# A change to a kernel

A Trainium2 kernel in raw Bass. Each change is traced through the code before it is run; then its result is given, and at the end why.

## The kernel

This version passes the check below. Parts that the changes do not touch are left out, as marked.

~~~python
from collections import deque
from contextlib import ExitStack
import concourse.bass as bass
from concourse import mybir
F32 = mybir.dt.float32
F16 = mybir.dt.float16
I32 = mybir.dt.int32
U8 = mybir.dt.uint8
ALU = mybir.AluOpType
ACT = mybir.ActivationFunctionType
AX = mybir.AxisListType
P = 128
G = 512
KH = 4
H = 512
QUAD = 4
UNIT = 8
RING = 6
# ... lines 19 to 22 left out
LANES = 2
LANE = 4
# ... lines 25 to 28 left out
ROW_SLOTS = 3
BANKS = 5
COUNT_BANKS = 3
# ... lines 32 to 42 stand in the diff
        self.seq_len, self.top_k = seq_len, top_k
        self.users, self.items, self.hidden = users, items, hidden
        self.low_seq = seq_len - P
        self.chunks = -(-items // P)
        self.pairs = self.chunks // 2
        self.groups = users // G
        self.blocks = users // P
        self.quads = G // QUAD
        self.units = G // UNIT
        self.width = next(n for n in range(512, 0, -1) if items % n == 0)
        self.strips = items // self.width
# ... lines 54 to 56 left out
        assert self.groups == 4 and self.rounds * SLOT == top_k
        assert self.items + self.copies - 1 <= self.chunks * P
        self.place_batches()
    def quads_by(self, i, half=1):
# ... lines 61 to 63 left out
    def place_batches(self):
# ... lines 65 to 74 left out
        done = 0
# ... lines 76 to 97 left out
def pooling_program(nc, pl, ids, ret_ids, emb, w_rec_t, b_rec, w_gate_t, b_gate, proj_t, proj_b,
                    emb_parts, pool_dram, ret_dram, out):
    NQ, NP, NG, NB, K = pl.chunks, pl.pairs, pl.groups, pl.blocks, pl.top_k
    NS, W = pl.strips, pl.width
    GROUP_BLOCKS = G // P
# ... lines 103 to 106 left out
        return sum(1 for turn, j in STEPS if turn <= t)
    def group_of_step(t, j):
        return j // GROUP_BLOCKS if t < NS else t // NS + 1
    with ExitStack() as scope:
        def sem(name):
            return scope.enter_context(nc.semaphore(name))
        def sb(name, shape, dt):
            return scope.enter_context(nc.sbuf_tensor(name, shape, dt))
        counts = sb("counts", [P, 2 * NQ * G], U8)
        ring = sb("ring", [P, RING * 2 * 2 * H], F16)
        mid = sb("mid", [P, STAGE * 4096 + CVT * 2048], U8)
        keys = sb("keys", [P, 12288 + 2 * 8 * NQ * 2 * 2], U8)
        row_hots_t = sb("row_hots", [P, 2 * 8 * P * 2], F16)
# ... lines 120 to 124 left out
        ones_f = sb("ones_f", [P, P], F32)
        identity = sb("identity", [P, P], F32)
        b_rec_t = sb("b_rec_t", [P, KH], F32)
        b_gate_t = sb("b_gate_t", [P, KH], F32)
        norm = sb("norm", [P, NORM], F32)
        small = sb("small", [P, 4], F32)
        expo = sb("expo", [P, 1], I32)
# ... lines 132 to 134 left out
        strip_sq = sb("strip_sq", [P, NS], F32)
        strip_scale = sb("strip_scale", [P, NS], F32)
        strip_unscale = sb("strip_unscale", [P, NS], F32)
        out_scale = sb("out_scale", [P, 2, 2], F32)
        def part_of(tile, at, bytes_, dt):
            return tile[:, at:at + bytes_].bitcast(dt)
        counts_v = counts[:].rearrange("p (t c u) -> p t c u", t=2, c=NQ)
        ring_v = ring[:].rearrange("p (s c t h) -> p s c t h", s=RING, c=2, t=2)
        stage = part_of(mid, 0, STAGE * 4096, F32).rearrange("p (s c h) -> p s c h", s=STAGE, c=2)
        cvt = part_of(mid, STAGE * 4096, CVT * 2048, F16).rearrange("p (s c u) -> p s c u", s=CVT, c=2)
        pool_out = part_of(mid, 0, 8192, F32).rearrange("p (m u) -> p m u", m=KH)
        raw = part_of(keys, 0, 4096, I32)
        chunk_of = part_of(keys, 4096, 4096, F32)
        clamped = part_of(keys, 4096, 4096, I32)
        row_key = part_of(keys, 8192, 2048, F16)
# ... lines 150 to 155 stand in the diff
        scratch_at = side + 3 * NORM_CHUNKS * H * 4
        wrapped = part_of(counts, scratch_at, NB * K * 4, F32)
        chunk_i = part_of(counts, scratch_at + NB * K * 4, NB * K * 4, I32)
# ... lines 159 to 170 stand in the diff
        parts_at = side + 2 * SW * 4
        strip_parts = part_of(counts, parts_at, 2 * 2 * SW * 2, F16).rearrange("p (s t k w) -> p s t k w", s=2, t=2, k=KH)
        square_junk = part_of(counts, parts_at, 2 * SW * 4, F32).rearrange("p (s k w) -> p s k w", s=2, k=KH)
        bias_at = parts_at + 2 * 2 * SW * 2
        bias = part_of(counts, bias_at, 2 * W * 4, F32).rearrange("p (s w) -> p s w", s=2)
        strip_pairs = -(-(2 * SW * 4) // (2 * G))
        bias_pairs = -(-(bias_at + 2 * W * 4 - side) // (2 * G))
# ... lines 178 to 180 left out
        slots.append(part_of(mid, 8192, 4096, F32).rearrange("p (a h) -> p a h", a=SLOT))
        slots += [part_of(counts, slots_at + 4096 * a, 4096, F32).rearrange("p (a h) -> p a h", a=SLOT) for a in range(3)]
        assert slots_at + 3 * 4096 <= 2 * NQ * G
        rows = ring[:, 0:ROW_SLOTS * ROWS * W * 2].bitcast(F32).rearrange("p (s v w) -> p s v w", s=ROW_SLOTS, v=ROWS)
        fused = [part_of(area, 0, 2 * KH * 2 * G * 2, F16).rearrange("p (t k u) -> p t k u", t=2, k=KH)
                 for area in (keys, mid)]
        pooled_ps = scope.enter_context(nc.psum_tensor("pooled_ps", [P, KH, 512], F32))
        count_ps = scope.enter_context(nc.psum_tensor("count_ps", [P, COUNT_BANKS, 512], F32))
        spare_ps = scope.enter_context(nc.psum_tensor("spare_ps", [P, 512], F32))
        dense_ps = [count_ps[:, 0], count_ps[:, 1]]
# ... lines 191 to 223 left out
        biases_in = sem("biases_in")
        rec_in = sem("rec_in")
        gate_in = sem("gate_in")
        pool_in = sem("pool_in")
# ... lines 228 to 233 stand in the diff
        fused_summed = sem("fused_summed")
        fused_scaled = sem("fused_scaled")
        fused_high = sem("fused_high")
        fused_low = sem("fused_low")
# ... lines 238 to 241 left out
        strip_scaled = sem("strip_scaled")
# ... lines 243 to 247 left out
        def wait_pair(eng, p):
            g, i = divmod(p, NP)
            if i == NP - 1:
                eng.wait_ge(pooled_done, KH * (g + 1))
# ... lines 252 to 274 left out
        def _(sp):
            def load_ids(g):
                if g > 0:
                    sp.wait_ge(ids_ready, g)
                sp.dma_start(raw, ids[:, g]).then_inc(ids_in, 16)
            def load_stage(i):
                sp.dma_start(stage[:, i % STAGE], table[:, 2 * i:2 * i + 2]).then_inc(stage_in[i % STAGE], 16)
            def store_parts(i):
                sp.wait_ge(low_made, i + 1)
                sp.dma_start(parts[:, 2 * i:2 * i + 2], ring_v[:, i % RING]).then_inc(ring_stored[i % RING], 16)
            def load_parts(p):
                i = p % NP
                wait_pair(sp, p - RING)
                if p - RING < NP:
                    sp.wait_ge(ring_stored[p % RING], 16 * ((p - RING) // RING + 1))
                sp.wait_ge(ring_stored[i % RING], 16 * (i // RING + 1))
                sp.dma_start(ring_v[:, p % RING], parts[:, 2 * i:2 * i + 2]).then_inc(ring_in[p % RING], 16)
            def store_pool(g):
                sp.wait_ge(pooled_moved, KH * (g + 1))
                sp.dma_start(pool_dram[g], pool_out).then_inc(pool_stored, 16)
# ... lines 295 to 301 stand in the diff
                if t >= 2:
                    sp.wait_ge(strip_low, t - 1)
                sp.dma_start(strip[:, t % 2], proj[:, :, c * W:(c + 1) * W]).then_inc(strip_in[t % 2], 16)
            def load_bias(t):
                c = t % NS
                if t >= 2:
                    sp.wait_ge(logits_moved, ended(t - 2))
                sp.dma_start(bias[:, t % 2], proj_b.rearrange("(a n) -> a n", a=1)[:, c * W:(c + 1) * W]
                             .broadcast_to((P, W))).then_inc(bias_in[t % 2], 16)
            load_ids(0)
            sp.dma_start(ret_rows[:], ret_ids).then_inc(ret_ids_in, 16)
            sp.dma_start(b_rec_t[:], b_rec).then_inc(biases_in, 16)
            sp.dma_start(b_gate_t[:], b_gate).then_inc(biases_in, 16)
            for n in range(NORM):
                if n >= 3:
                    sp.wait_ge(norm_squared, n - 2)
# ... lines 318 to 329 left out
            for g in range(1, NG):
                for i in range(NP):
                    load_parts(g * NP + i)
                    if i == 12:
                        store_pool(g - 1)
# ... lines 335 to 347 stand in the diff
                            load_strip(0)
                            load_strip(1)
            sp.wait_ge(cvt_made, (NG - 1) * NP + bias_pairs)
            load_bias(0)
            load_pool(2)
            store_pool(NG - 1)
# ... lines 354 to 360 stand in the diff
        @block0.gpsimd
        def _(pool):
            source = emb.rearrange("p (c h) -> (p c) h", h=H)
            def column(block, n):
                return bass.IndirectOffsetOnAxis(ret_rows[:, block * K + n:block * K + n + 1], 0)
            def gather_batch(block, r):
                group = pl.group_of[block, r]
                event = pl.freed_by[block, r]
                if event is not None:
                    kind = event[0]
                    if kind == "low":
                        pool.wait_ge(low_made, NP)
                    elif kind == "cvt":
                        pool.wait_ge(cvt_made, NG * NP)
# ... lines 375 to 388 left out
            def gather_lane(block, turn):
                lane = block if block < LANES else 0
                for n in range(turn * LANE, min(turn * LANE + LANE, K)):
                    a = n % LANE
                    to, landed = gathered[:, lane * LANE + a], sum_in[lane][a]
                    if turn == 0:
                        pool.indirect_dma_start(to, None, source, column(block, n)).then_inc(landed, 16)
                    else:
                        pool.wait_ge(landed, lane_landed(block, a) - 16 * len(range(a, K, LANE)) + 16 * turn)
                        pool.indirect_dma_start(to, None, source, column(block, n), compute_op=ALU.add).then_inc(landed, 16)
# ... lines 399 to 415 left out
            def load_ret(g):
                assert stored >= 4 * g + 4
                for block in range(4 * g, 4 * g + 4):
                    wait_ret_stored(pool, block)
# ... lines 420 to 426 stand in the diff
                if index == 3:
                    store_lane(0)
# ... lines 429 to 459 left out
        def _(dve):
# ... lines 461 to 489 left out
            def split_low(i):
                dve.wait_ge(high_made, i + 1)
                dve.scalar_tensor_tensor(ring_v[:, i % RING, :, 1, :], stage[:, i % STAGE], small[:, 1:2],
                                         ring_v[:, i % RING, :, 0, :], ALU.mult, ALU.subtract).then_inc(low_made, 1)
# ... lines 494 to 502 left out
            def move_pooled(g):
                if g > 0:
                    dve.wait_ge(pool_stored, 16 * g)
                for m in range(KH):
                    dve.wait_ge(pooled_done, KH * g + m + 1)
                    dve.tensor_tensor(pool_out[:, m], pooled_ps[:, m], recip[:], ALU.mult).then_inc(pooled_moved, 1)
            def finish_lane(block):
                at = (block if block < LANES else 0) * LANE
                for a in range(LANE):
                    dve.wait_ge(sum_in[at // LANE][a], lane_landed(block, a))
                dve.tensor_tensor(gathered[:, at:at + 2], gathered[:, at:at + 2], gathered[:, at + 2:at + 4], ALU.add)
                dve.drain()
                dve.tensor_tensor(gathered[:, at], gathered[:, at], gathered[:, at + 1], ALU.add).then_inc(lane_made, 1)
# ... lines 516 to 527 left out
            def mix(g):
                dve.wait_ge(dense_moved, 12 * (g + 1))
# ... lines 530 to 533 left out
                dve.drain().then_inc(gate_used, 1)
                dve.tensor_tensor(user_t, user_t, ret_t, ALU.add).then_inc(fused_made, 1)
            def scale_fused(g):
# ... lines 537 to 540 left out
                dve.drain().then_inc(fused_scaled, 1)
            def fused_part(g, part):
                return fused[g // 2][:, part, :, (g % 2) * G:(g % 2 + 1) * G]
            def low_fused(g):
                dve.wait_ge(fused_high, g + 1)
                dve.scalar_tensor_tensor(fused_part(g, 1), user_t, fused_scale[:, g:g + 1], fused_part(g, 0),
                                         ALU.mult, ALU.subtract).then_inc(fused_low, 1)
            def scale_strip(c):
                dve.wait_ge(strip_summed, c + 1)
                dve.drain()
                scale_from_squares(dve, spare_ps[:, c % 2:c % 2 + 1], expo[:], strip_scale[:, c:c + 1],
                                   strip_unscale[:, c:c + 1])
                dve.drain().then_inc(strip_scaled, 1)
            def low_strip(t):
                c = t % NS
                dve.wait_ge(strip_high, t + 1)
                dve.scalar_tensor_tensor(strip_parts[:, t % 2, 1], strip[:, t % 2], strip_scale[:, c:c + 1],
                                         strip_parts[:, t % 2, 0], ALU.mult, ALU.subtract).then_inc(strip_low, 1)
            def scale_out(t):
                c = t % NS
                first, last = (0, 2) if t < NS else (t // NS + 1, t // NS + 2)
# ... lines 562 to 574 stand in the diff
            dve.tensor_scalar(last_row_i, last_row_i, pl.copies - 1, None, ALU.bitwise_and)
            dve.drain()
            dve.tensor_scalar(last_row, last_row_i, float(pl.items - 1), None, ALU.add)
# ... lines 578 to 580 left out
            def make_ret_rows(first, last):
                at = slice(first * K, last * K)
                dve.tensor_scalar(wrapped[:, at], ret_rows[:, at], 0.0, float(pl.items), ALU.is_lt, ALU.mult)
                dve.drain()
                dve.tensor_tensor(wrapped[:, at], wrapped[:, at], ret_rows[:, at], ALU.add)
                dve.drain()
                dve.tensor_scalar(ret_rows[:, at], wrapped[:, at], 0.0, last_row, ALU.max, ALU.min)
# ... lines 588 to 611 left out
            for g in range(NG):
# ... lines 613 to 616 left out
                for i in range(NP):
# ... lines 618 to 623 left out
                    if g + 1 < NG:
# ... lines 625 to 627 left out
                    if g == 0 and i + 3 < NP:
                        split_low(i + 3)
                    before = adds_by_pass(g, i - 1) if i > 0 else adds_by_pass(g - 1, NP - 1)
# ... lines 631 to 637 stand in the diff
                            low_strip(0)
                if g + 2 < NG:
                    prepare_ids(g + 2)
                    make_hots((g + 2) * pl.units)
                    make_hots((g + 2) * pl.units + 1)
            move_pooled(NG - 1)
# ... lines 644 to 646 left out
            for n, (t, j) in enumerate(STEPS):
# ... lines 648 to 653 left out
                dve.scalar_tensor_tensor(rows[:, r % ROW_SLOTS, v], logit_ps[n % BANKS][:, 0:W],
                                         out_scale[:, t % 2, j // GROUP_BLOCKS:j // GROUP_BLOCKS + 1], bias[:, t % 2],
                                         ALU.mult, ALU.add).then_inc(logits_moved, 1)
                if j == 1 and t + 1 < NS:
                    scale_strip(t + 1)
                if j == (3 if t < NS else 1) and t + 1 < TURNS:
                    low_strip(t + 1)
                    if (t + 1) % NS > 0:
                        scale_out(t + 1)
# ... lines 663 to 669 stand in the diff
                    dve.drain()
        @block0.scalar
        def _(act):
            def move_quad(q):
                g, k = divmod(q, pl.quads)
                act.wait_ge(quad_counted, q + 1)
                act.activation(counts_v[:, g % 2, :, k * QUAD:(k + 1) * QUAD],
                               count_ps[:, q % COUNT_BANKS, 0:QUAD * NQ].rearrange("p (u c) -> p c u", u=QUAD),
                               ACT.Copy).then_inc(quad_moved, 1)
            def square_norm(n):
                act.wait_ge(norm_in[n % 3], 16 * (n // 3 + 1))
                act.activation(norm_stage[:, n % 3], norm_stage[:, n % 3], ACT.Square, accum_out=norm[:, n:n + 1])\
                    .then_inc(norm_squared, 1)
            def split_high(i):
# ... lines 684 to 687 left out
                act.activation(ring_v[:, i % RING, :, 0, :], stage[:, i % STAGE], ACT.Copy, scale=small[:, 1:2])\
                    .then_inc(high_made, 1)
            def widen(p):
                g, i = divmod(p, NP)
                if i == 0:
                    act.wait_ge(quad_moved, (g + 1) * pl.quads)
# ... lines 694 to 716 stand in the diff
            def high_fused(g):
                act.wait_ge(fused_scaled, g + 1)
                if g == 0:
                    act.wait_ge(quad_counted, NG * pl.quads)
                    act.wait_ge(present_counted, NG)
                if g == 2:
                    act.wait_ge(pool_stored, 16 * NG)
# ... lines 724 to 737 stand in the diff
                if c >= 2:
                    act.wait_ge(logits_made, ended(c - 2))
                act.activation(square_junk[:, c % 2], strip[:, c % 2], ACT.Square, accum_out=strip_sq[:, c:c + 1])\
                    .then_inc(strip_squared, 1)
            def high_strip(t):
                c = t % NS
                act.wait_ge(strip_in[t % 2], 16 * (t // 2 + 1))
                act.wait_ge(strip_scaled, c + 1)
                if t >= 2:
                    act.wait_ge(logits_made, ended(t - 2))
                act.activation(strip_parts[:, t % 2, 0], strip[:, t % 2], ACT.Copy, scale=strip_scale[:, c:c + 1])\
                    .then_inc(strip_high, 1)
            def store_rows(r):
                t, j = STEPS[r * ROWS]
                c = t % NS
                first = group_of_step(t, j) * GROUP_BLOCKS
# ... lines 754 to 771 left out
            for g in range(NG):
                moved = 0
                for i in range(NP):
# ... lines 775 to 777 left out
                    if g + 1 < NG:
# ... lines 779 to 781 left out
                        if g == 0 and i + 3 < NP:
                            split_high(i + 3)
                        if i == NP - 1:
# ... lines 785 to 791 stand in the diff
                            act.wait_ge(cvt_made, NP * (NG - 1) + i)
                            high_strip(0)
# ... lines 794 to 800 stand in the diff
                    store_rows(n // ROWS - 1)
            store_rows(LAST // ROWS - 1)
# ... lines 803 to 805 left out
        def _(pe):
            def count_present(g):
# ... lines 808 to 810 left out
                asked = present[:].rearrange("p (k t v) -> p k t v", t=2, v=2)
                for part in range(2):
                    last = pe.matmul(spare_ps[:].rearrange("p (k v) -> p k v", v=2), ones_h[:], asked[:, :, part, :],
                                     start=(part == 0), stop=(part == 1))
                last.then_inc(present_counted, 1)
            def count_quad(q):
# ... lines 817 to 820 left out
                for u in range(QUAD):
                    pair, v = divmod(q % 2 * QUAD + u, 2)
                    to = count_ps[:, q % COUNT_BANKS, u * NQ:(u + 1) * NQ]
                    for part in range(2):
                        last = pe.matmul(to, row_hots[:, slot, pair * 2 + part, :, v],
                                         chunk_hots[:, slot, pair * 2 + part, :, v],
                                         start=(part == 0), stop=(part == 1))
                last.then_inc(quad_counted, 1)
            def pool_half(g, i, half):
# ... lines 830 to 836 left out
                for m in range(half * KH // 2, (half + 1) * KH // 2):
                    if i == 0 and g > 0:
                        pe.wait_ge(pooled_moved, KH * (g - 1) + m + 1)
                    for c in range(2):
                        for part in range(2):
                            last = pe.matmul(pooled_ps[:, m], ring_v[:, p % RING, c, part, m * P:(m + 1) * P],
                                             cvt[:, p % CVT, c], start=(i == 0 and c == 0 and part == 0),
                                             stop=(i == NP - 1 and c == 1 and part == 1))
                    if i == NP - 1:
# ... lines 846 to 895 stand in the diff
            def make_logits(n):
                t, j = STEPS[n]
# ... lines 898 to 900 left out
                if j % GROUP_BLOCKS == 0:
                    pe.wait_ge(fused_low, g + 1)
                if n == 0:
                    pe.wait_ge(pooled_moved, KH * NG)
# ... lines 905 to 907 left out
                for k in range(KH):
                    for at, (f, w) in enumerate(((0, 0), (0, 1), (1, 0))):
                        last = pe.matmul(logit_ps[n % BANKS][:, 0:W], fused[g // 2][:, f, k, at_user:at_user + P],
                                         strip_parts[:, t % 2, w, k, :],
                                         start=(k == 0 and at == 0), stop=(k == KH - 1 and at == 2))
                last.then_inc(logits_made, 1)
            pe.wait_ge(consts_made, 1)
            count_present(0)
            for q in range(pl.quads):
                count_quad(q)
                if q == 108:
                    pe.wait_ge(norm_squared, NORM)
                    pe.matmul(pooled_ps[:, 0, 0:NORM], ones_f[:], norm[:], start=True, stop=True)\
                        .then_inc(norm_summed, 1)
            for g in range(NG):
                counted = 0
                for i in range(NP):
                    if g == 0 and i == 0:
                        pe.wait_ge(scale_made, 1)
                    if g + 1 < NG and i == 10:
                        count_present(g + 1)
                    for half in range(2):
                        while g + 1 < NG and counted < pl.quads_by(i, half):
                            count_quad((g + 1) * pl.quads + counted)
# ... lines 932 to 945 stand in the diff
    dve.tensor_scalar(expo, expo, float(EXP_BIAS + 2), None, ALU.add)
    dve.drain()
    dve.tensor_scalar(expo, expo, 1, None, ALU.logical_shift_right)
    dve.drain()
    dve.tensor_scalar(expo, expo, -1.0, float(2 * EXP_BIAS + F16_TOP + 1), ALU.mult, ALU.add)
    dve.drain()
    dve.tensor_scalar(expo, expo, float(2 * EXP_BIAS - 1), None, ALU.min)
    dve.drain()
    dve.tensor_scalar(scale.bitcast(I32), expo, 23, None, ALU.logical_shift_left)
    dve.drain()
    dve.tensor_scalar(expo, expo, -1.0, float(2 * EXP_BIAS), ALU.mult, ALU.add)
    dve.drain()
    dve.tensor_scalar(unscale.bitcast(I32), expo, 23, None, ALU.logical_shift_left)
def kernel(r_sequence_ids, r_retrieved_indices, L0_rec_item_embeddings, L0_rec_W_rec, L0_rec_b_rec,
# ... lines 960 to 965 left out
    items, hidden = table.shape
# ... lines 967 to 993 left out
~~~

## The check

Each version is built for the chip and then run in the instruction-level simulator with its race detector on. The run must end, and the outputs must be finite and agree with the reference within bounds. A version can fail by a data race, a semaphore race, a deadlock, NaN or inf, wrong values, a read of memory that it has not written, or a refusal by the build. The simulator fills memory that was never written with NaN and refuses most reads of bytes that still belong to an earlier tile.

## Change 1, to the kernel above

~~~diff
--- before.py
+++ after.py
@@ -32,11 +32,23 @@
 ABSENT = 512.0
 F16_TOP = 14
 EXP_BIAS = 127
-PIECES_PASS = {0: (7, 8, 9, 10, 11, 12, 13, 14, 15, 16, 17, 18), 1: (28, 29, 30, 31, 33, 34, 35, 36, 37, 38, 39, 40)}
-PIECES_LOGITS = {2: (100, 102, 104, 106, 112, 113, 114, 115, 117, 119, 121, 123),
-                 3: (160, 162, 164, 166, 256, 257, 258, 259, 261, 263, 265, 267)}
-MIX_PASS, SUM_PASS, LOW_PASS = {0: 20, 1: 42}, {0: 23, 1: 45}, {0: 24, 1: 46}
-MIX_LOGITS, SUM_LOGITS, LOW_LOGITS = {2: 125, 3: 270}, {2: 130, 3: 275}, {2: 132, 3: 277}
+USER, TURN, GATE = range(3)
+FIRST_TURN = [(kind, m) for kind in (TURN, USER, GATE) for m in range(KH)]
+FIRST_USER = [(kind, m) for kind in (USER, TURN, GATE) for m in range(KH)]
+ORDER = {0: FIRST_TURN, 1: FIRST_TURN, 2: FIRST_USER, 3: FIRST_USER}
+PASS = {
+    0: dict(pool=10, pieces=(8, 9, 10, 11, 12, 13, 14, 15, 21, 22, 23, 24), square=16, sum=17, high=18, low=19,
+            mix=26, fsum=28, flow=29),
+    1: dict(pool=32, pieces=(33, 33, 34, 34, 35, 35, 36, 36, 42, 43, 44, 45), square=37, sum=38, high=39, low=40,
+            mix=46, fsum=48, flow=48),
+}
+LOGITS = {
+    2: dict(pool=96, pieces=(100, 102, 104, 106, 112, 113, 114, 115, 124, 126, 128, 130), square=117, sum=119, high=120,
+            low=122, mix=132, fsum=137, flow=139),
+    3: dict(pool=150, pieces=(152, 154, 156, 158, 256, 257, 258, 259, 268, 270, 272, 274), square=261, sum=263, high=264,
+            low=266, mix=276, fsum=281, flow=283),
+}
+WEIGHTS = dict(square=(3, 4), sum=5, high=(6, 7), low=(6, 7))
 ADDS_PASS = (0, 26, 52, 126)
 class Plan:
     def __init__(self, seq_len, top_k, users, items, hidden):
@@ -150,6 +162,7 @@
         chunk_key = part_of(keys, 10240, 2048, F16)
         chunk_hots = part_of(keys, 12288, 2 * 8 * NQ * 4, F16).rearrange("p (s k c v) -> p s k c v", s=2, k=8, v=2)
         row_hots = row_hots_t[:].rearrange("p (s k c v) -> p s k c v", s=2, k=8, v=2)
+        ret_high_t = sb("ret_high_part", [P, KH * G], F16)
         present = sb("present", [P, 2 * G], F16)
         side = 2 * NQ * G // 2
         norm_stage = part_of(counts, side, 3 * NORM_CHUNKS * H * 4, F32).rearrange("p (s n) -> p s n", s=3)
@@ -159,12 +172,27 @@
         columns_i = part_of(counts, scratch_at + 2 * NB * K * 4, P * 4, I32)
         last_row_i = part_of(counts, scratch_at + 2 * NB * K * 4 + P * 4, 4, I32)
         last_row = part_of(counts, scratch_at + 2 * NB * K * 4 + P * 4 + 4, 4, F32)
-        w_rec = part_of(counts, 0, 8192, F32).rearrange("p (k n) -> p k n", k=KH)
-        w_gate = part_of(counts, 8192, 16384, F32).rearrange("p (k n) -> p k n", k=2 * KH)
-        pool_t = part_of(counts, 24576, 8192, F32).rearrange("p (k u) -> p k u", k=KH)
-        gate_t = pool_t
+        w_rec = part_of(counts, 0, 8192, F16).rearrange("p (t k n) -> p t k n", t=2, k=KH)
+        w_gate = part_of(counts, 8192, 16384, F16).rearrange("p (t k n) -> p t k n", t=2, k=2 * KH)
+        pool_t = part_of(counts, 32768, 8192, F32).rearrange("p (k u) -> p k u", k=KH)
+        gate_t = row_hots_t[:].bitcast(F32).rearrange("p (k u) -> p k u", k=KH)
         user_t = part_of(counts, 32768, 8192, F32).rearrange("p (k u) -> p k u", k=KH)
         ret_t = part_of(counts, 40960, 8192, F32).rearrange("p (k u) -> p k u", k=KH)
+        user_parts = part_of(counts, 24576, 8192, F16).rearrange("p (t k u) -> p t k u", t=2, k=KH)
+        pool_parts = user_parts
+        user_junk = part_of(counts, 24576, 8192, F32).rearrange("p (k u) -> p k u", k=KH)
+        ret_high = ret_high_t[:].rearrange("p (k u) -> p k u", k=KH)
+        ret_low = [present[:].rearrange("p (k u) -> p k u", k=KH // 2),
+                   part_of(keys, 16384, 2048, F16).rearrange("p (k u) -> p k u", k=KH // 2)]
+        ret_junk = gate_t
+        few = part_of(keys, 16384 + 2048, 128, F32)
+        weight_sq, weight_scale, weight_unscale = few[:, 0:2], few[:, 2:4], few[:, 4:6]
+        user_unscale = few[:, 6:7]
+        both_sq, both_scale, gate_unscale = few[:, 8:16], few[:, 16:20], few[:, 20:24]
+        raw_rec = part_of(counts, 24576, 8192, F32).rearrange("p (k n) -> p k n", k=KH)
+        raw_gate = part_of(counts, 32768, 16384, F32).rearrange("p (k n) -> p k n", k=2 * KH)
+        w_rec_junk = part_of(counts, 0, 8192, F32).rearrange("p (k n) -> p k n", k=KH)
+        w_gate_junk = part_of(counts, 8192, 16384, F32).rearrange("p (k n) -> p k n", k=2 * KH)
         ret_raw = row_hots_t[:].bitcast(F32).rearrange("p (b h) -> p b h", b=4)
         SW = KH * W
         strip = part_of(counts, side, 2 * SW * 4, F32).rearrange("p (s k w) -> p s k w", s=2, k=KH)
@@ -228,6 +256,18 @@
         raw_in = sem("raw_in")
         dense_made = sem("dense_made")
         dense_moved = sem("dense_moved")
+        weight_squared = sem("weight_squared")
+        weight_summed = sem("weight_summed")
+        weight_scaled = sem("weight_scaled")
+        weight_high = sem("weight_high")
+        weight_low = sem("weight_low")
+        pool_high = sem("pool_high")
+        pool_low = sem("pool_low")
+        both_squared = sem("both_squared")
+        both_summed = sem("both_summed")
+        both_scaled = sem("both_scaled")
+        both_high = sem("both_high")
+        both_low = sem("both_low")
         gate_used = sem("gate_used")
         fused_made = sem("fused_made")
         fused_squared = sem("fused_squared")
@@ -295,7 +335,9 @@
             def load_pool(g):
                 sp.wait_ge(pool_stored, 16 * (g + 1))
                 if g > 0:
-                    sp.wait_ge(gate_used, g)
+                    sp.wait_ge(fused_low, g)
+                else:
+                    sp.wait_ge(weight_low, 2)
                 sp.dma_start(pool_t, pool_dram[g]).then_inc(pool_in, 16)
             def load_strip(t):
                 c = t % NS
@@ -335,13 +377,13 @@
                     if i == 20 and g == 1:
                         load_ids(3)
                     if g == NG - 1:
-                        if i == 5:
+                        if i == 4:
                             sp.wait_ge(cvt_made, (NG - 1) * NP)
-                            sp.dma_start(w_rec, w_rec_t.rearrange("(k p) n -> p k n", p=P)).then_inc(rec_in, 16)
+                            sp.dma_start(raw_rec, w_rec_t.rearrange("(k p) n -> p k n", p=P)).then_inc(rec_in, 16)
+                            sp.dma_start(raw_gate, w_gate_t.rearrange("(k p) n -> p k n", p=P)).then_inc(gate_in, 16)
+                        if i == 14:
                             load_pool(0)
-                        if i == 8:
-                            sp.dma_start(w_gate, w_gate_t.rearrange("(k p) n -> p k n", p=P)).then_inc(gate_in, 16)
-                        if i == 29:
+                        if i == 35:
                             load_pool(1)
                         if i == 34:
                             sp.wait_ge(cvt_made, (NG - 1) * NP + strip_pairs)
@@ -354,7 +396,7 @@
             for t in range(TURNS):
                 if t + 2 < TURNS:
                     load_strip(t + 2)
-                if t == 17:
+                if t == 18:
                     load_pool(3)
                 if t + 1 < TURNS:
                     load_bias(t + 1)
@@ -420,7 +462,7 @@
                 if g == 0:
                     pool.wait_ge(quad_counted, NG * pl.quads)
                 else:
-                    pool.wait_ge(dense_made, 12 * (g - 1) + 8)
+                    pool.wait_ge(gate_used, g)
                 pool.dma_start(ret_raw, ret_dram[:, 4 * g:4 * g + 4]).then_inc(raw_in, 16)
             stored = SUMMED
             for index, (block, r) in enumerate(pl.batches):
@@ -562,13 +604,60 @@
                 dve.drain()
                 dve.tensor_scalar(out_scale[:, t % 2, 0:last - first], fused_unscale[:, first:last],
                                   strip_unscale[:, c:c + 1], None, ALU.mult)
-            def dense_step(at, mix_at, sum_at, low_at):
-                for g in range(NG):
-                    if mix_at.get(g) == at:
+            def scale_weights():
+                dve.wait_ge(weight_summed, 1)
+                for w in range(2):
+                    dve.drain()
+                    scale_from_squares(dve, spare_ps[:, 8 + w:9 + w], expo[:], weight_scale[:, w:w + 1],
+                                       weight_unscale[:, w:w + 1])
+                dve.drain()
+                dve.tensor_scalar(user_unscale, weight_unscale[:, 0:1], small[:, 2:3], None, ALU.mult)
+                dve.drain().then_inc(weight_scaled, 1)
+            def low_weight(w):
+                raw_w, parts_w = ((raw_rec, w_rec), (raw_gate, w_gate))[w]
+                dve.wait_ge(weight_high, w + 1)
+                dve.scalar_tensor_tensor(parts_w[:, 1], raw_w, weight_scale[:, w:w + 1], parts_w[:, 0],
+                                         ALU.mult, ALU.subtract).then_inc(weight_low, 1)
+            def low_pool(g):
+                dve.wait_ge(pool_high, g + 1)
+                dve.scalar_tensor_tensor(pool_parts[:, 1], pool_t, small[:, 1:2], pool_parts[:, 0],
+                                         ALU.mult, ALU.subtract).then_inc(pool_low, 1)
+            def scale_both(g):
+                dve.wait_ge(both_summed, g + 1)
+                dve.drain()
+                scale_from_squares(dve, spare_ps[:, 10 + g:11 + g], expo[:], both_scale[:, g:g + 1],
+                                   gate_unscale[:, g:g + 1])
+                dve.drain()
+                dve.tensor_scalar(gate_unscale[:, g:g + 1], gate_unscale[:, g:g + 1], weight_unscale[:, 1:2], None, ALU.mult)
+                dve.drain().then_inc(both_scaled, 1)
+            def low_both(g):
+                dve.wait_ge(both_high, 2 * g + 1)
+                dve.scalar_tensor_tensor(user_parts[:, 1], user_t, both_scale[:, g:g + 1], user_parts[:, 0],
+                                         ALU.mult, ALU.subtract).then_inc(both_low, 1)
+                dve.wait_ge(both_high, 2 * g + 2)
+                for half in range(2):
+                    at = slice(half * KH // 2, (half + 1) * KH // 2)
+                    dve.scalar_tensor_tensor(ret_low[half], ret_t[:, at], both_scale[:, g:g + 1], ret_high[:, at],
+                                             ALU.mult, ALU.subtract).then_inc(both_low, 1)
+            def dense_step(at, places):
+                if places is PASS:
+                    if WEIGHTS["sum"] == at:
+                        scale_weights()
+                    for w in range(2):
+                        if WEIGHTS["low"][w] == at:
+                            low_weight(w)
+                for g, place in places.items():
+                    if place["pool"] == at:
+                        low_pool(g)
+                    if place["sum"] == at:
+                        scale_both(g)
+                    if place["low"] == at:
+                        low_both(g)
+                    if place["mix"] == at:
                         mix(g)
-                    if sum_at.get(g) == at:
+                    if place["fsum"] == at:
                         scale_fused(g)
-                    if low_at.get(g) == at:
+                    if place["flow"] == at:
                         low_fused(g)
             dve.wait_ge(columns_made, 1)
             dve.tensor_copy(pair_columns[:], columns_i.rearrange("p (c a) -> p c a", a=1).broadcast_to((P, P, 2)))
@@ -631,7 +720,7 @@
                     for k in range(before, adds_by_pass(g, i)):
                         add_batch(k)
                     if g == NG - 1:
-                        dense_step(i, MIX_PASS, SUM_PASS, LOW_PASS)
+                        dense_step(i, PASS)
                         if i == 38:
                             scale_strip(0)
                         if i == 42:
@@ -663,7 +752,7 @@
                         dve.drain()
                 for k in range(adds_by_block(n - 1), adds_by_block(n)):
                     add_batch(k)
-                dense_step(n, MIX_LOGITS, SUM_LOGITS, LOW_LOGITS)
+                dense_step(n, LOGITS)
                 if t + 1 in (NS, 2 * NS) and n + 1 == ended(t):
                     dve.drain()
                     scale_out(t + 1)
@@ -694,23 +783,48 @@
                 if p >= CVT:
                     wait_pair(act, p - CVT)
                 act.activation(cvt[:, p % CVT], counts_v[:, g % 2, 2 * i:2 * i + 2], ACT.Copy).then_inc(cvt_made, 1)
-            def move_dense(g, piece):
-                z = 12 * g + piece
+            def square_weight(w):
+                act.wait_ge((rec_in, gate_in)[w], 16)
+                act.activation((w_rec_junk, w_gate_junk)[w], (raw_rec, raw_gate)[w], ACT.Square,
+                               accum_out=weight_sq[:, w:w + 1]).then_inc(weight_squared, 1)
+            def high_weight(w):
+                act.wait_ge(weight_scaled, 1)
+                act.activation((w_rec, w_gate)[w][:, 0], (raw_rec, raw_gate)[w], ACT.Copy,
+                               scale=weight_scale[:, w:w + 1]).then_inc(weight_high, 1)
+            def high_pool(g):
+                act.wait_ge(pool_in, 16 * (g + 1))
+                if g == 0:
+                    act.wait_ge(weight_low, 2)
+                act.activation(pool_parts[:, 0], pool_t, ACT.Copy, scale=small[:, 1:2]).then_inc(pool_high, 1)
+            def move_dense(g, s):
+                z = 12 * g + s
+                kind, m = ORDER[g][s]
+                source = dense_ps[s % 2]
                 act.wait_ge(dense_made, z + 1)
-                m = piece % KH
-                source = dense_ps[piece % 2]
-                if piece < 4:
+                if kind == USER:
                     if g > 0:
                         act.wait_ge(fused_low, g)
-                    if z == 0:
+                    else:
                         act.wait_ge(biases_in, 32)
-                    act.activation(user_t[:, m], source, ACT.Identity, bias=b_rec_t[:, m:m + 1]).then_inc(dense_moved, 1)
-                elif piece < 8:
+                    act.activation(user_t[:, m], source, ACT.Identity, scale=user_unscale,
+                                   bias=b_rec_t[:, m:m + 1]).then_inc(dense_moved, 1)
+                elif kind == TURN:
                     if g > 0:
                         act.wait_ge(fused_made, g)
+                    else:
+                        act.wait_ge(weight_low, 2)
                     act.activation(ret_t[:, m], source, ACT.Copy, scale=1.0 / K).then_inc(dense_moved, 1)
                 else:
-                    act.activation(gate_t[:, m], source, ACT.Sigmoid, bias=b_gate_t[:, m:m + 1]).then_inc(dense_moved, 1)
+                    act.activation(gate_t[:, m], source, ACT.Sigmoid, scale=gate_unscale[:, g:g + 1],
+                                   bias=b_gate_t[:, m:m + 1]).then_inc(dense_moved, 1)
+            def square_both(g):
+                act.activation(user_junk, user_t, ACT.Square, accum_out=both_sq[:, 2 * g:2 * g + 1])
+                act.activation(ret_junk, ret_t, ACT.Square, accum_out=both_sq[:, 2 * g + 1:2 * g + 2])\
+                    .then_inc(both_squared, 1)
+            def high_both(g):
+                act.wait_ge(both_scaled, g + 1)
+                act.activation(user_parts[:, 0], user_t, ACT.Copy, scale=both_scale[:, g:g + 1]).then_inc(both_high, 1)
+                act.activation(ret_high, ret_t, ACT.Copy, scale=both_scale[:, g:g + 1]).then_inc(both_high, 1)
             def square_fused(g):
                 act.wait_ge(fused_made, g + 1)
                 act.activation(ret_t, user_t, ACT.Square, accum_out=fused_sq[:, g:g + 1]).then_inc(fused_squared, 1)
@@ -724,14 +838,26 @@
                     act.wait_ge(added, pl.mid_until)
                 act.activation(fused[g // 2][:, 0, :, (g % 2) * G:(g % 2 + 1) * G], user_t, ACT.Copy,
                                scale=fused_scale[:, g:g + 1]).then_inc(fused_high, 1)
-            def dense_step(at, pieces, mix_at, sum_at):
-                for g in range(NG):
+            def dense_step(at, places):
+                if places is PASS:
+                    for w in range(2):
+                        if WEIGHTS["square"][w] == at:
+                            square_weight(w)
+                        if WEIGHTS["high"][w] == at:
+                            high_weight(w)
+                for g, place in places.items():
+                    if place["pool"] == at:
+                        high_pool(g)
                     for piece in range(12):
-                        if g in pieces and pieces[g][piece] == at:
+                        if place["pieces"][piece] == at:
                             move_dense(g, piece)
-                    if mix_at.get(g) == at:
+                    if place["square"] == at:
+                        square_both(g)
+                    if place["high"] == at:
+                        high_both(g)
+                    if place["mix"] == at:
                         square_fused(g)
-                    if sum_at.get(g) == at:
+                    if place["fsum"] == at:
                         high_fused(g)
             def square_strip(c):
                 act.wait_ge(strip_in[c % 2], 16 * (c // 2 + 1))
@@ -785,7 +911,7 @@
                             widen(p + 1)
                             widen(p + 2)
                     else:
-                        dense_step(i, PIECES_PASS, MIX_PASS, SUM_PASS)
+                        dense_step(i, PASS)
                         if i == 34:
                             square_strip(0)
                         if i == 38:
@@ -794,7 +920,7 @@
             for n, (t, j) in enumerate(STEPS):
                 if j == 0 and t + 1 < NS:
                     square_strip(t + 1)
-                dense_step(n, PIECES_LOGITS, MIX_LOGITS, SUM_LOGITS)
+                dense_step(n, LOGITS)
                 if j == (2 if t < NS else 0) and t + 1 < TURNS:
                     high_strip(t + 1)
                 if n >= ROWS + 2 and n % ROWS == 2:
@@ -846,50 +972,74 @@
                         last.then_inc(pooled_done, 1)
                 if i < NP - 1 and half == 1:
                     last.then_inc(pair_pooled, 1)
-            def dense_piece(g, piece):
-                z = 12 * g + piece
-                m = piece % KH
-                to = dense_ps[piece % 2]
+            def split_products(to, weights, high, low, m, first, last):
+                for k in range(KH):
+                    for at, (w, x) in enumerate(((0, high[k]), (0, low[k]), (1, high[k]))):
+                        done = pe.matmul(to, weights[:, w, k, m * P:(m + 1) * P], x,
+                                         start=(first and k == 0 and at == 0), stop=(last and k == KH - 1 and at == 2))
+                return done
+            def dense_piece(g, s):
+                z = 12 * g + s
+                kind, m = ORDER[g][s]
+                to = dense_ps[s % 2]
                 if z >= 2:
                     pe.wait_ge(dense_moved, z - 1)
-                if piece < 4:
-                    pe.wait_ge(rec_in, 16)
-                    pe.wait_ge(pool_in, 16 * (g + 1))
-                    for k in range(KH):
-                        last = pe.matmul(to, w_rec[:, k, m * P:(m + 1) * P], pool_t[:, k],
-                                         start=(k == 0), stop=(k == KH - 1))
-                elif piece < 8:
+                if kind == USER:
+                    pe.wait_ge(weight_low, 2)
+                    pe.wait_ge(pool_low, g + 1)
+                    high, low = ([pool_parts[:, t, k] for k in range(KH)] for t in range(2))
+                    last = split_products(to, w_rec, high, low, m, True, True)
+                elif kind == TURN:
                     pe.wait_ge(raw_in, 16 * (g + 1))
                     for b in range(4):
                         last = pe.transpose(to[:, b * P:(b + 1) * P], ret_raw[:, b, m * P:(m + 1) * P], identity[:])
                 else:
-                    pe.wait_ge(gate_in, 16)
-                    pe.wait_ge(dense_moved, 12 * g + 8)
-                    for k in range(2 * KH):
-                        last = pe.matmul(to, w_gate[:, k, m * P:(m + 1) * P],
-                                         user_t[:, k] if k < KH else ret_t[:, k - KH],
-                                         start=(k == 0), stop=(k == 2 * KH - 1))
+                    pe.wait_ge(both_low, 3 * g + 3)
+                    high, low = ([user_parts[:, t, k] for k in range(KH)] for t in range(2))
+                    split_products(to, w_gate[:, :, 0:KH], high, low, m, True, False)
+                    high, low = [ret_high[:, k] for k in range(KH)], [ret_low[k // 2][:, k % 2] for k in range(KH)]
+                    last = split_products(to, w_gate[:, :, KH:2 * KH], high, low, m, False, True)
                 last.then_inc(dense_made, 1)
-            def wait_sums_read(strips, groups):
+            sums_made = {"weight": 0, "both": 0, "fused": 0, "strip": 0}
+            def wait_sums_read(kind):
                 pe.wait_ge(recip_made, NG)
-                if strips > 0:
-                    pe.wait_ge(strip_scaled, strips)
-                if groups > 0:
-                    pe.wait_ge(fused_scaled, groups)
+                if sums_made["weight"] > 0:
+                    pe.wait_ge(weight_scaled, sums_made["weight"])
+                if sums_made["both"] > 0:
+                    pe.wait_ge(both_scaled, sums_made["both"])
+                if sums_made["fused"] > 0:
+                    pe.wait_ge(fused_scaled, sums_made["fused"])
+                if sums_made["strip"] > 0:
+                    pe.wait_ge(strip_scaled, sums_made["strip"])
+                sums_made[kind] += 1
+            def sum_weights():
+                wait_sums_read("weight")
+                pe.wait_ge(weight_squared, 2)
+                pe.matmul(spare_ps[:, 8:10], ones_f[:], weight_sq, start=True, stop=True).then_inc(weight_summed, 1)
+            def sum_both(g):
+                wait_sums_read("both")
+                pe.wait_ge(both_squared, g + 1)
+                pe.matmul(spare_ps[:, 10 + g:11 + g], ones_f[:], both_sq[:, 2 * g:2 * g + 1], start=True, stop=False)
+                pe.matmul(spare_ps[:, 10 + g:11 + g], ones_f[:], both_sq[:, 2 * g + 1:2 * g + 2], start=False, stop=True)\
+                    .then_inc(both_summed, 1)
             def sum_fused(g):
-                wait_sums_read((0, 1, 18, 25)[g], g)
+                wait_sums_read("fused")
                 pe.wait_ge(fused_squared, g + 1)
                 pe.matmul(spare_ps[:, 4 + g:5 + g], ones_f[:], fused_sq[:, g:g + 1], start=True, stop=True)\
                     .then_inc(fused_summed, 1)
-            def dense_step(at, pieces, sum_at):
-                for g in range(NG):
+            def dense_step(at, places):
+                if places is PASS and WEIGHTS["sum"] == at:
+                    sum_weights()
+                for g, place in places.items():
                     for piece in range(12):
-                        if g in pieces and pieces[g][piece] == at:
+                        if place["pieces"][piece] == at:
                             dense_piece(g, piece)
-                    if sum_at.get(g) == at:
+                    if place["sum"] == at:
+                        sum_both(g)
+                    if place["fsum"] == at:
                         sum_fused(g)
             def sum_strip(c):
-                wait_sums_read(c, 1 if c == 0 else 2 if c < 18 else 3)
+                wait_sums_read("strip")
                 pe.wait_ge(strip_squared, c + 1)
                 pe.matmul(spare_ps[:, c % 2:c % 2 + 1], ones_f[:], strip_sq[:, c:c + 1], start=True, stop=True)\
                     .then_inc(strip_summed, 1)
@@ -932,14 +1082,14 @@
                             counted += 1
                         pool_half(g, i, half)
                     if g == NG - 1:
-                        dense_step(i, PIECES_PASS, SUM_PASS)
+                        dense_step(i, PASS)
                         if i == 36:
                             sum_strip(0)
             for n, (t, j) in enumerate(STEPS):
                 make_logits(n)
                 if j == 1 and t + 1 < NS:
                     sum_strip(t + 1)
-                dense_step(n, PIECES_LOGITS, SUM_LOGITS)
+                dense_step(n, LOGITS)
 def scale_from_squares(dve, squares, expo, scale, unscale):
     dve.tensor_scalar(expo, squares.bitcast(I32), 23, None, ALU.logical_shift_right)
     dve.drain()
~~~

### Trace

1. Hunks in order.
- Constants: schedules `PASS`, `LOGITS`, `WEIGHTS`; groups 0 and 1 run TURN pieces before USER.
- New tile `ret_high_t`, 4096 bytes a partition.
- Views: fp16 `w_rec`/`w_gate` at `counts` 0..24576; `raw_rec`, `user_parts`, `pool_parts`, `user_junk` at 24576..32768; `pool_t` = `user_t` at 32768..40960; `raw_gate` 32768..49152; `gate_t` = `ret_junk` = `ret_raw`; `ret_low` in `present` and `keys`; `few` in `keys`.
- Twelve new semaphores.
- SP: `load_pool` waits `fused_low`/`weight_low`; weight loads at i=4; pool loads at i=14, 35, t=18.
- Pool: `load_ret` waits `gate_used`.
- DVE: `scale_weights`, `low_weight`, `low_pool`, `scale_both`, `low_both`.
- ACT: `square_weight`, `high_weight`, `high_pool`, `square_both`, `high_both`, new `move_dense`.
- PE: `split_products`, `sum_weights`, `sum_both` on `spare_ps` columns 8..13, counted `wait_sums_read`.

2. Sizes. The old tuple `(0, 1, 18, 25)` gives NS=25. A table of 12500 items fits: W=500, NQ=98, NP=49, last i=48, which matches `flow=48`. The input shapes are left out, so this is an inference. `keys` is then 12288+64·98 = 18560 bytes, and `few` spans 18432..18560, an exact fit. `counts` half 0 is 50176 bytes, above 49152. The SBUF total cannot be formed, since STAGE, CVT and several tiles are left out.

3. Legality. The new matmuls take fp16 operands into fp32 PSUM, N=512, one bank. The sums are fp32 with N of 1 or 2. ACT takes pointer scale and bias. `scale_from_squares` reads one PSUM input. The three-dimensional `scalar_tensor_tensor` operands have matching shapes: [4,512], [8,512], [2,512]. No printed operand is illegal.

4. Weight chain, last pass (g=3). Are the raw loads ordered after the last widen of group 2? `sp.wait_ge(cvt_made, (NG - 1) * NP)` = 147 precedes both. The junk writes on ACT follow `rec_in`/`gate_in`, so they inherit that order. `weight_sq` lies over `chunk_hots`; ACT has already waited `quad_counted` to 512 in `move_quad`. `high_weight` overwrites the junk after `weight_scaled`, which follows `weight_summed` and `weight_squared` 2. `low_weight` waits `weight_high`. Each link has its wait.

5. Earlier sums. `sum_weights` at i=5 waits `recip_made` 4, formerly first needed at i=23. DVE blocks at i=5 in `scale_weights`. The line that raises `recip_made` is left out. The writer of `small[:, 2:3]`, read for `user_unscale`, is also left out.

6. Pool load 0. ACT blocks at i=10 on `pool_in` 16. SP reaches i=14 after `load_parts(161)`, which needs pair 155 (i=8); PE raises `pair_pooled` for it before its dense step. `weight_low` 2 comes at DVE i=7. No cycle forms. `pool_t` overwrites `raw_gate` after `weight_low` 2; `pool_parts` over `raw_rec` and `ret_t` over `raw_gate` carry the same wait. USER moves overwrite `pool_t` with `user_t` only after `dense_made`, and PE waited `pool_low` first. The position of `load_ret(0)` among the gather batches is left out.

7. `square_both(0)`. Group 0 pieces: z=0..3 TURN at i=8..11, z=4..7 USER at i=12..15.
- z=6, i=14: ACT writes `user_t[:, 2]`, `dense_moved` becomes 7 on completion.
- z=7, i=15: ACT writes `user_t[:, 3]`, `dense_moved` becomes 8 on completion.
- i=16: `act.activation(user_junk, user_t, ACT.Square, accum_out=both_sq[:, 0:1])` reads all four slices. The function holds no `wait_ge` and no drain.
Does a wait through PE order these writes before the read? ACT's last dense wait is `dense_made` ≥ 8. PE's piece z=7 waited `dense_moved` ≥ z−1 = 6. That covers z=0..5: all of `ret_t` and `user_t[:, 0:2]`. PE first waits for 7 at z=8, i=21. The removed `pe.wait_ge(dense_moved, 12 * g + 8)` was the only wait for 8 before a reader, and its replacement `both_low` lies downstream of `square_both`. Any `widen` between i=15 and 16 waits on a pooled pair, which carries nothing about `dense_moved` 7 or 8. DVE reads `dense_moved` only in `mix` at i=26.

8. Does queue order on ACT suffice? The Trainium skill, "VectorE: DVE Perf Modes", states that a same-engine read-after-write without a semaphore reads stale data on DVE, notes the same for a ScalarE accumulator output, and says the compiler treats such a pair as needing a semaphore. The kernel itself writes ACT-to-ACT waits: `act.wait_ge(quad_moved, ...)` in `widen` and `act.wait_ge(cvt_made, ...)` before `high_strip(0)`. So the writes of `user_t[:, 2]` and `user_t[:, 3]` and the read at i=16 have no ordering edge on any schedule. The gap recurs in group 1 (pieces at 36, square at 37). In groups 2 and 3 the last pieces are TURN (n=115 then 117, n=259 then 261), so it falls on `ret_t[:, 2:4]` in the second Square.

9. The junk writes of `square_both`. `user_junk` covers `pool_parts` and `ret_junk` covers `ret_raw`, both read by PE. ACT's wait on `dense_made` 8 follows those reads, which closes the question.

10. Rest of the chain. `sum_both` waits `both_squared`; the increment sits on the second Square only. Its two matmuls form one group (`start` True, then False) with nothing between them in the bank. `wait_sums_read` waits for every earlier sum to be read before writing `spare_ps`; every such scale step sits earlier in the DVE program (strip sum at 36, `both` at 38 on PE; `scale_both(1)` then `scale_strip(0)` at DVE i=38). PE's `sum_both(1)` needs `strip_scaled` 1, raised by `scale_strip(0)` at i=38. DVE runs `dense_step(38)` first, and its `scale_both(1)` waits `both_summed` 2. This contradicts the claim just made and is taken up next.

11. Correction. PE order: i=36 `sum_strip(0)` sets `sums_made["strip"]` to 1. At i=38 `sum_both(1)` therefore emits `pe.wait_ge(strip_scaled, 1)`. DVE order at i=38: `dense_step(i, PASS)` → `scale_both(1)` → `dve.wait_ge(both_summed, 2)`, and only afterwards `if i == 38: scale_strip(0)`. PE waits for DVE's later instruction while DVE waits for PE. This is a certain deadlock at i=38 of the last pass, later than i=16.

12. Remaining moves. `load_pool(1)` at SP i=35 needs pair 29 and `fused_low` 1 (i=29), while ACT blocks at 32. `load_pool(3)` at t=18 follows `load_strip(20)`, which needs `strip_low` 19 at n=147, before ACT's n=150. `load_ret(g)` waits `gate_used` g, after `mix` has read `gate_t`. These hold.

13. Weighing. Two faults are certain on every schedule. The unordered ACT read of `user_t` in `square_both(0)` is met at i=16 of the last pass. The PE–DVE cycle over `strip_scaled` and `both_summed` is met at i=38 of that pass. The simulator reaches the race first. The deadlock becomes the report if the detector lets the same-engine pair through or reports races only at the end of a run. The unseen `recip_made` position and the SBUF total remain open. The forecast is a data race on `user_t`, with deadlock second.

Verdict before the run: it fails with a data race (chance of passing: 2 in 100).

### Result

The version failed with a data race.

~~~text
RaceCondition: Single-core race (core 0)
READ(counts) without proper synchronization with prior op WRITE(counts) which is Activation instruction #752, but this READ is only synchronized with Activation instructions through #750.
Prior Instruction I-9595 : ACT Activation wait:S[biases_in]>=32 out=[dt.float32@counts_set+9216:[[25088, 128], [1, 512]]] in=[dt.float32@count_ps_set:[[1536, 128], [1, 512]], dt.float32@b_rec_t_set+2:[[4, 128], [1, 1]], dt.float32@keys_set+4614:[[4640, 128], [1, 1]], 0] func=ActivationFunctionType.Identity  update:S[dense_moved]++1
Current Instruction I-9603 : ACT Activation out=[dt.float32@counts_set+6144:[[25088, 128], [1, 2048]], dt.float32@keys_set+4616:[[4640, 128], [1, 1]]] in=[dt.float32@counts_set+8192:[[25088, 128], [1, 2048]], 0, 1, 0] func=ActivationFunctionType.Square 
~~~

## Trying a fix

Steps 7 and 8 found it: I-9595 writes `user_t[:, 2]` (`counts` 9216 = 8192 + 2·512, #752); I-9603, `square_both(0)`'s first Square, is ordered only through #750. ACT itself must wait for `dense_moved` 12g + 8. Step 11's cycle is cured too: `scale_strip(0)` must precede `scale_both(1)`.

~~~diff
--- before.py
+++ after.py
@@ -722,5 +722,5 @@
                     if g == NG - 1:
                         dense_step(i, PASS)
-                        if i == 38:
+                        if i == 37:
                             scale_strip(0)
                         if i == 42:
@@ -819,4 +819,5 @@
                                    bias=b_gate_t[:, m:m + 1]).then_inc(dense_moved, 1)
             def square_both(g):
+                act.wait_ge(dense_moved, 12 * g + 8)
                 act.activation(user_junk, user_t, ACT.Square, accum_out=both_sq[:, 2 * g:2 * g + 1])
                 act.activation(ret_junk, ret_t, ACT.Square, accum_out=both_sq[:, 2 * g + 1:2 * g + 2])\
~~~

In every group the first eight pieces are the USER and TURN moves, so 12g + 8 covers both Squares, and each counted move precedes the wait on ACT. At 37, `scale_strip(0)` needs only PE's sum from 36, and `scale_both(1)` at 38 then finds `strip_scaled` 1 raised. The open risk is the left-out place of `load_ret` among Pool's batches: its later `gate_used` wait could close a cycle with the adds. Values look sound, so passing is likelier than not. Chance of passing: 72 in 100.

The patched version passed the check.

The patched version passed, so the added wait orders both Squares and no other fault shows in the check; it was not run on a chip. The patch cures the reported race and keeps the whole change. Moving `scale_strip(0)` to 37 breaks the cycle by the printed order, but no run tested that hunk alone. The wait on `strip_scaled` is PE's, in `sum_both(1)`; `scale_both(1)` itself waits for `both_summed` 2.

## Why change 1 failed

The rule is in the message: an ACT read needs synchronization with an earlier ACT write of the same bytes, and queue order does not count. The Trainium skill, "VectorE: DVE Perf Modes", agrees: it says that AWS's compiler treats a same-engine read-after-write as needing a semaphore.

Before the change, PE read these slices after `pe.wait_ge(dense_moved, 12 * g + 8)`, and ACT read `user_t` only after `fused_made`.

Harm on a chip is unsettled here: both runs were in the simulator. That page measures stale reads for DVE tiles and for a ScalarE accumulator output used as the next op's `scale` operand.

The trace in hindsight. Step 7 decided it. The message confirms step 2's inference: rows of 25088 and 4640 fp32 give NQ=98 and 18560 bytes. The build accepted the SBUF total.

Step 10, "every such scale step sits earlier", is false: `scale_strip(0)` followed `scale_both(1)`; step 11 corrected it. Step 12, "`strip_low` 19 at n=147", is false: `low_strip(18)` runs at t=17, j=3, which is n=139 with eight steps a turn (`STEPS` is left out).

Step 11's deadlock follows from the printed code, but no run showed it, and it has no part in the reported race. Steps 5 and 6 left open the lines around `recip_made` and `load_ret(0)`; the pass shows that neither stops the patched version.

To carry over. In raw Bass, when an instruction reads a tile that earlier instructions of its own engine wrote, work out which producer count its waits really cover, including through other engines. Here the lagged wait `z - 1` left the last two writes unordered.
